# First raw-semaphore version of a fused cross-attention and block-scaled FP8 SwiGLU layer, with per-engine loops and a software-pipelined FFN

A Trainium2 kernel in raw Bass, reviewed for correctness before it was run.

## The reference

~~~python
import numpy as np
import jax
import jax.numpy as jnp
def _softmax(x, axis=-1):
    return jax.nn.softmax(x, axis=axis)
def _gelu(x):
    return jax.nn.gelu(x, approximate=True)
def _silu(x):
    return jax.nn.silu(x)
def _sigmoid(x):
    return jax.nn.sigmoid(x)
def _layernorm(x, axis=-1, eps=1e-05):
    m = jnp.mean(x, axis=axis, keepdims=True)
    v = jnp.var(x, axis=axis, keepdims=True)
    return (x - m) / jnp.sqrt(v + eps)
def _scatter_add(tgt, idx, src, axis=0):
    return tgt.at[idx].add(src)
def _segment_sum(src, seg, n):
    return jax.ops.segment_sum(src, seg, n)
kernel_name = 'mk_xattn_ffn_d1_seqx_r4_d18965'
def setup_inputs(seed: int=0):
    np.random.seed(seed)
    _w = jnp.asarray
    def _rec_inputs():
        import jax
        import jax.numpy as jnp
        _rk = jax.random.key(seed)
        x = 7.22e-05 + 1 * jax.random.normal(jax.random.fold_in(_rk, 1), (4, 512, 512), jnp.float32)
        _lenS = 512 - jax.random.randint(jax.random.fold_in(_rk, 7), (4,), 0, max(1, 512 // 4) + 1, jnp.int32)
        _lenS2 = 512 - jax.random.randint(jax.random.fold_in(_rk, 8), (4,), 0, max(1, 512 // 4) + 1, jnp.int32)
        _ctx_1024P = jax.random.normal(jax.random.fold_in(_rk, 11), (4, 16, 256), jnp.float32)
        _ctx_1024c = jax.random.dirichlet(jax.random.fold_in(_rk, 511), 0.3 * jnp.ones((16,), jnp.float32), (4, 512))
        _ctx_1024t = jnp.einsum('bsk,bkd->bsd', _ctx_1024c, _ctx_1024P)
        _ctx_1024t = _ctx_1024t * jax.lax.rsqrt(jnp.mean(jnp.square(_ctx_1024t)) + 1e-12) * 0.953939
        ctx_1024 = 2.81802e-05 + 1.00001 * (_ctx_1024t + 0.3 * jax.random.normal(jax.random.fold_in(_rk, 611), (4, 512, 256), jnp.float32))
        return (x, ctx_1024)
    x, ctx_1024 = _rec_inputs()
    def _L0_xattn_setup():
        import jax, jax.numpy as jnp
        import numpy as np
        key = jax.random.key(seed)
        ks = jax.random.split(key, 6)
        B, L, N, C, D = (8, 128, 512, 256, 128)
        return {'teacher_logits': jax.random.normal(ks[0], (B, L, N), dtype=jnp.float32), 'teacher_features': jax.random.normal(ks[1], (B, N, C), dtype=jnp.float32), 'Wq': jax.random.normal(ks[2], (D, C), dtype=jnp.float32) * (1.0 / np.sqrt(C)), 'bq': jnp.zeros((D,), dtype=jnp.float32), 'Wk': jax.random.normal(ks[3], (D, C), dtype=jnp.float32) * (1.0 / np.sqrt(C)), 'bk': jnp.zeros((D,), dtype=jnp.float32)}
    _L0_xattn_all = _L0_xattn_setup()
    _L0_xattn_in = {k: v for k, v in _L0_xattn_all.items() if k in ('Wq', 'bq', 'Wk', 'bk')}
    del _L0_xattn_all
    def _L0_ffn_setup():
        import jax, jax.numpy as jnp
        import numpy as np
        _FP8_MAX = 448.0
        _BLOCK = 32
        _EPS = 1e-30
        def _mx_dequant(t):
            rows, feat = t.shape
            blocks = t.reshape(rows, feat // _BLOCK, _BLOCK)
            max_abs = jnp.max(jnp.abs(blocks), axis=-1)
            scales = jnp.maximum(max_abs / _FP8_MAX, _EPS)
            q = (blocks / scales[..., None]).astype(jnp.float8_e4m3fn).astype(jnp.float32)
            return (q * scales[..., None]).reshape(rows, feat)
        def _mx_linear(x2d, w):
            return _mx_dequant(x2d) @ _mx_dequant(w).T
        key = jax.random.key(seed)
        k1, k2, k3, k4 = jax.random.split(key, 4)
        B, S, H, I = (2, 256, 512, 2048)
        return {'x': jax.random.normal(k1, (B, S, H), dtype=jnp.float32), 'gate_w': jax.random.normal(k2, (I, H), dtype=jnp.float32) * 0.02, 'up_w': jax.random.normal(k3, (I, H), dtype=jnp.float32) * 0.02, 'down_w': jax.random.normal(k4, (H, I), dtype=jnp.float32) * 0.02}
    _L0_ffn_all = _L0_ffn_setup()
    _L0_ffn_in = {k: v for k, v in _L0_ffn_all.items() if k in ('gate_w', 'up_w', 'down_w')}
    del _L0_ffn_all
    return {'x': x, 'ctx_1024': ctx_1024, 'L0_xattn_Wq': _L0_xattn_in['Wq'], 'L0_xattn_bq': _L0_xattn_in['bq'], 'L0_xattn_Wk': _L0_xattn_in['Wk'], 'L0_xattn_bk': _L0_xattn_in['bk'], 'L0_ffn_gate_w': _L0_ffn_in['gate_w'], 'L0_ffn_up_w': _L0_ffn_in['up_w'], 'L0_ffn_down_w': _L0_ffn_in['down_w']}
def reference(x, ctx_1024, L0_xattn_Wq, L0_xattn_bq, L0_xattn_Wk, L0_xattn_bk, L0_ffn_gate_w, L0_ffn_up_w, L0_ffn_down_w):
    import jax
    import jax.numpy as jnp
    def _L0_xattn_ref(teacher_logits, teacher_features, Wq, bq, Wk, bk):
        import jax, jax.numpy as jnp
        import numpy as np
        query = jnp.einsum('bnc,dc->bnd', teacher_features, Wq) + bq
        key = jnp.einsum('bnc,dc->bnd', teacher_features, Wk) + bk
        energy = jnp.einsum('bnd,bmd->bnm', query, key)
        attention = jax.nn.softmax(energy, axis=-1)
        x_m = jnp.einsum('bln,bmn->blm', teacher_logits, attention)
        return x_m
    def _L0_ffn_ref(x, gate_w, up_w, down_w):
        import jax, jax.numpy as jnp
        import numpy as np
        _FP8_MAX = 448.0
        _BLOCK = 32
        _EPS = 1e-30
        def _mx_dequant(t):
            rows, feat = t.shape
            blocks = t.reshape(rows, feat // _BLOCK, _BLOCK)
            max_abs = jnp.max(jnp.abs(blocks), axis=-1)
            scales = jnp.maximum(max_abs / _FP8_MAX, _EPS)
            q = (blocks / scales[..., None]).astype(jnp.float8_e4m3fn).astype(jnp.float32)
            return (q * scales[..., None]).reshape(rows, feat)
        def _mx_linear(x2d, w):
            return _mx_dequant(x2d) @ _mx_dequant(w).T
        B, S, H = x.shape
        x2d = x.reshape(B * S, H)
        gate = _mx_linear(x2d, gate_w)
        up = _mx_linear(x2d, up_w)
        h = jax.nn.silu(gate) * up
        out = _mx_linear(h, down_w)
        return out.reshape(B, S, H)
    x = x + _L0_xattn_ref(_layernorm(x, axis=-1), ctx_1024, L0_xattn_Wq, L0_xattn_bq, L0_xattn_Wk, L0_xattn_bk)
    x = x + _L0_ffn_ref(_layernorm(x, axis=-1), L0_ffn_gate_w, L0_ffn_up_w, L0_ffn_down_w)
    return x
_drawn_inputs = setup_inputs
def setup_inputs(seed=0):
    import zlib
    import numpy as np
    out = dict(_drawn_inputs(seed))
    spreads = {'L0_xattn_bq': (0.0, 0.1), 'L0_xattn_bk': (0.0, 0.1)}
    factors = {}
    for name, (base, spread) in spreads.items():
        noise = np.random.default_rng([zlib.crc32(name.encode()), seed]).standard_normal(out[name].shape)
        drawn = base * np.exp(spread * noise) if base else spread * noise
        out[name] = jnp.asarray(drawn.astype(out[name].dtype))
    for name, factor in factors.items():
        out[name] = (out[name] * factor).astype(out[name].dtype)
    return out
~~~

## The kernel

A first version; none has passed the check yet.

The kernel computes layer norm, cross-attention and a residual add for four batches. In the same loop it quantises one quarter of the gate, up and down weights per batch to e4m3 values, transposes them and stores them as fp16 high and low parts. A second pipelined loop over sixteen row tiles normalises and quantises each row, runs gate, up, SiLU and down as three-term fp16 products, adds the residual and stores the result. Every engine runs its own hardware loop, and counting semaphores order all buffers, with wait values computed from the loop index.

~~~python
from contextlib import ExitStack
import concourse.bass as bass
from concourse import mybir
F32 = mybir.dt.float32
BF16 = mybir.dt.bfloat16
F16 = mybir.dt.float16
I32 = mybir.dt.int32
ALU = mybir.AluOpType
ACT = mybir.ActivationFunctionType
AX = mybir.AxisListType
P = 128
BLOCK = 32
FP8_MAX = 448.0
TINY = 1e-30
LN_EPS = 1e-5
MAGIC = float(2 ** 20)
MAGIC_FLOOR = 1.5 * 2 ** 14
EXPONENT_BITS = 0x7F800000
X_SCALE = float(2 ** 10)
ROOM = 64.0
STAGE1_STEPS = 26
SLOT_STEPS = 15
def xattn_ffn(nc, x, ctxT, wqT, bq, wkT, bk, gate_w, up_w, down_w, ident, out):
    B, L, H = x.shape
    C = ctxT.shape[1]
    I = gate_w.shape[0]
    LT = L // P
    HT = H // P
    CT = C // P
    IT = I // P
    CH = I // 512
    RT = B * LT
    UNIT = 2048
    GROUPS = UNIT // 512
    assert L == H == 512 and C % P == 0 and CH == B and HT == B and IT == 4 * GROUPS
    x_rows = x.rearrange("b (t p) h -> b p t h", p=P)
    out_rows = out.rearrange("b (t p) h -> (b t) p h", p=P)
    ctx_cols = ctxT.rearrange("b (t p) n -> b p t n", p=P)
    gate_rows = gate_w.rearrange("(c t p) h -> c p t h", p=P, t=4)
    up_rows = up_w.rearrange("(c t p) h -> c p t h", p=P, t=4)
    down_rows = down_w.rearrange("(c p) i -> c p i", p=P)
    with ExitStack() as stack:
        def sb(name, shape, dt):
            return stack.enter_context(nc.sbuf_tensor(name, shape, dt))
        def bank(name):
            return stack.enter_context(nc.psum_tensor(name, [P, 512], F32))
        def sem(name):
            return stack.enter_context(nc.semaphore(name))
        X = sb("X", [P, RT, H], F32)
        gu_hi = sb("gu_hi", [P, HT, 2, CH, 512], F16)
        gu_lo = sb("gu_lo", [P, HT, 2, CH, 512], F16)
        dn_hi = sb("dn_hi", [P, IT, H], F16)
        dn_lo = sb("dn_lo", [P, IT, H], F16)
        W = [sb(f"W{k}", [P, UNIT], F32) for k in range(3)]
        absW = sb("absW", [P, UNIT], BF16)
        AT = sb("AT", [P, HT, 512], F32)
        XT = sb("XT", [P, HT, 512], F32)
        probs = sb("probs", [P, LT, 512], F32)
        ctx_sb = sb("ctx_sb", [P, CT, 512], F32)
        qT = sb("qT", [P, 512], F32)
        kT = sb("kT", [P, 512], F32)
        xn = sb("xn", [P, 2, H], F32)
        wq_sb = sb("wq_sb", [P, CT, P], F32)
        wk_sb = sb("wk_sb", [P, CT, P], F32)
        bq_sb = sb("bq_sb", [P, 1], F32)
        bk_sb = sb("bk_sb", [P, 1], F32)
        idf = sb("idf", [P, P], F32)
        neg_id = sb("neg_id", [P, P], F16)
        NB = UNIT // BLOCK
        amax = sb("amax", [P, NB], F32)
        scale = sb("scale", [P, 3, NB], F32)
        rscale = sb("rscale", [P, NB], F32)
        dscale = sb("dscale", [P, NB], F32)
        smax = sb("smax", [P, 3], F32)
        umax = sb("umax", [P, 3], F32)
        pow2 = sb("pow2", [P, 1], F32)
        rpow2 = sb("rpow2", [P, 1], F32)
        unscale = sb("unscale", [P, 3, 4], F32)
        stats = sb("stats", [P, LT, 6], F32)
        mv = sb("mv", [P, LT, 2], F32)
        veps = sb("veps", [P, LT], F32)
        rstd = sb("rstd", [P, LT], F32)
        nmean = sb("nmean", [P, LT], F32)
        nmr = sb("nmr", [P, LT], F32)
        mhalf = sb("mhalf", [P, LT], F32)
        nmax = sb("nmax", [P, LT], F32)
        esum = sb("esum", [P, LT], F32)
        rsum = sb("rsum", [P, LT], F32)
        xstats = sb("xstats", [P, 6], F32)
        xmv = sb("xmv", [P, 2], F32)
        XB = H // BLOCK
        xamax = sb("xamax", [P, XB], F32)
        xscale = sb("xscale", [P, XB], F32)
        xrscale = sb("xrscale", [P, XB], F32)
        xdscale = sb("xdscale", [P, XB], F32)
        hpow2 = sb("hpow2", [P, 1], F32)
        odown = sb("odown", [P, 4], F32)
        h = W[0]
        hw = W[1]
        silu = probs
        hT_hi = AT[:, 0:2, :].bitcast(F16).rearrange("p a n -> p (a n)")
        hT_lo = AT[:, 2:4, :].bitcast(F16).rearrange("p a n -> p (a n)")
        xT_hi = XT[:, 0, :].bitcast(F16)[:, 0:512]
        xT_lo = XT[:, 0, :].bitcast(F16)[:, 512:1024]
        xw = XT[:, 1, :]
        absX = XT[:, 2, :].bitcast(BF16)[:, 0:512]
        G = [bank(f"G{i}") for i in range(4)]
        TB = [bank(f"TB{i}") for i in range(2)]
        AB = [bank(f"AB{i}") for i in range(2)]
        consts_in = sem("consts_in")
        x_in = sem("x_in")
        ctx_in = sem("ctx_in")
        w_in = [sem(f"w_in{k}") for k in range(3)]
        out_written = sem("out_written")
        dve_step = sem("dve_step")
        pool_step = sem("pool_step")
        const_ready = sem("const_ready")
        stats_ready = sem("stats_ready")
        rstd_ready = sem("rstd_ready")
        xn_ready = sem("xn_ready")
        att_ready = sem("att_ready")
        att_taken = sem("att_taken")
        energy_ready = sem("energy_ready")
        nmax_ready = sem("nmax_ready")
        exp_ready = sem("exp_ready")
        probs_ready = sem("probs_ready")
        xm_ready = sem("xm_ready")
        g_free = sem("g_free")
        smax_ready = sem("smax_ready")
        umax_ready = sem("umax_ready")
        wv_ready = sem("wv_ready")
        wabs_ready = sem("wabs_ready")
        wabs_used = sem("wabs_used")
        wd_ready = sem("wd_ready")
        turned = sem("turned")
        hi_ready = sem("hi_ready")
        rest_ready = sem("rest_ready")
        lo_ready = sem("lo_ready")
        xs_ready = sem("xs_ready")
        xr_ready = sem("xr_ready")
        xnorm_ready = sem("xnorm_ready")
        xv_ready = sem("xv_ready")
        xabs_ready = sem("xabs_ready")
        xd_ready = sem("xd_ready")
        x_turned = sem("x_turned")
        xhi_ready = sem("xhi_ready")
        xrest_ready = sem("xrest_ready")
        xlo_ready = sem("xlo_ready")
        gate_ready = sem("gate_ready")
        up_ready = sem("up_ready")
        silu_ready = sem("silu_ready")
        h_ready = sem("h_ready")
        hv_ready = sem("hv_ready")
        habs_ready = sem("habs_ready")
        hd_ready = sem("hd_ready")
        down_ready = sem("down_ready")
        down_taken = sem("down_taken")
        class Steps:
            def __init__(self, s):
                self.s, self.base, self.n, self.turn, self.each = s, 0, 0, 0, 0
            def done(self, instruction):
                instruction.then_inc(self.s, 1)
                self.n += 1
            @property
            def value(self):
                return self.turn * self.each + (self.base + self.n)
            def enter(self, turn, each):
                self.base, self.n, self.turn, self.each = self.base + self.n, 0, turn, each
            def leave(self, turns):
                assert self.n == self.each, (self.n, self.each)
                self.base, self.n, self.turn, self.each = self.base + turns * self.each, 0, 0, 0
        UNITS = 3 * B
        LAST = RT - 1
        def slots(eng, slot):
            slot(-1, gu=False, hidden=False, result=False)
            slot(0, hidden=False, result=False)
            slot(1, result=False)
            yield
            slot(LAST, rows=False)
            slot(LAST + 1, gu=False, rows=False)
            slot(LAST + 2, gu=False, rows=False, hidden=False)
        def unit_part(gu, dn, k, g, b):
            if k < 2:
                return gu[:, g, k, b, :]
            return dn[:, 4 * g:4 * g + 4, bass.ds(b * P, P)]
        def alone(eng):
            eng.wait_ge(consts_in, 80)
        block = stack.enter_context(nc.Block())
        @block.sync
        def _(sp):
            def loads(b, first):
                if not first:
                    sp.wait_ge(att_ready, 10 * b - 8)
                sp.dma_start(ctx_sb[:, :, :], ctx_cols[b]).then_inc(ctx_in, 16)
                sp.dma_start(X[:, bass.ds(b * LT, LT), :], x_rows[b]).then_inc(x_in, 16)
                for k, rows in enumerate((gate_rows, up_rows, down_rows)):
                    if not first:
                        sp.wait_ge(turned, 12 * b - 12 + 4 * k + 4)
                    dst = W[k][:, :] if k == 2 else W[k][:, :].rearrange("p (t n) -> p t n", n=H)
                    sp.dma_start(dst, rows[b]).then_inc(w_in[k], 16)
            for dst, src in ((wq_sb[:, :, :], wqT.rearrange("(t p) d -> p t d", p=P)),
                             (wk_sb[:, :, :], wkT.rearrange("(t p) d -> p t d", p=P)),
                             (bq_sb[:, :], bq), (bk_sb[:, :], bk), (idf[:, :], ident)):
                sp.dma_start(dst, src).then_inc(consts_in, 16)
            loads(0, True)
            with sp.Fori(1, B) as b:
                loads(b, False)
            with sp.Fori(0, RT) as r:
                sp.wait_ge(down_taken, r + 2)
                sp.dma_start(out_rows[r], X[:, r, :]).then_inc(out_written, 16)
            sp.wait_ge(out_written, 16 * RT)
        @block.gpsimd
        def _(pool):
            own = Steps(pool_step)
            def inverse_std(m, n, ready):
                own.done(nc.gpsimd.tensor_scalar(veps[:, 0:n], m[:, :, 1], LN_EPS, 1.0, ALU.add, ALU.mult))
                own.done(nc.gpsimd.tensor_scalar(nmean[:, 0:n], m[:, :, 0], -1.0, 0.0, ALU.mult, ALU.add))
                pool.wait_ge(pool_step, own.value)
                own.done(nc.gpsimd.tensor_tensor(rstd[:, 0:n], veps[:, 0:n], mhalf[:, 0:n], ALU.pow))
                pool.wait_ge(pool_step, own.value)
                nc.gpsimd.tensor_tensor(nmr[:, 0:n], nmean[:, 0:n], rstd[:, 0:n], ALU.mult).then_inc(ready, 1)
            own.done(nc.gpsimd.memset(mhalf[:, :], -0.5))
            pool.wait_ge(pool_step, own.value)
            with pool.Fori(0, B) as b:
                own.enter(b, 3)
                alone(pool)
                pool.wait_ge(stats_ready, b + 1)
                inverse_std(mv, LT, rstd_ready)
                for k in range(3):
                    alone(pool)
                    pool.wait_ge(smax_ready, 3 * b + (k + 1))
                    nc.gpsimd.partition_all_reduce(umax[:, k:k + 1], smax[:, k:k + 1], P,
                                                   bass.bass_isa.ReduceOp.max).then_inc(umax_ready, 1)
                own.leave(B)
            with pool.Fori(0, RT) as r:
                own.enter(r, 3)
                alone(pool)
                pool.wait_ge(xs_ready, r + 1)
                inverse_std(xmv[:, :].unsqueeze(1), 1, xr_ready)
                own.leave(RT)
        @block.tensor
        def _(pe):
            def turn4(dst, tiles):
                for j, t in enumerate(tiles):
                    last = pe.matmul(dst[:, j * P:(j + 1) * P], t, idf[:, :], is_transpose=True,
                                     start=(j == 0), stop=(j == 3))
                return last
            def turn_group(n, tiles):
                which, count = n
                pe.wait_ge(lo_ready, count + 1)
                turn4(TB[which], tiles).then_inc(turned, 1)
            def subtract_hi(n, hi):
                which, count = n
                pe.wait_ge(hi_ready, count + 1)
                pe.matmul(TB[which][:, :], neg_id[:, :], hi, start=False, stop=True,
                          skip_group_check=True).then_inc(rest_ready, 1)
            pe.wait_ge(consts_in, 80)
            pe.wait_ge(const_ready, 1)
            with pe.Fori(0, B) as b:
                def att_bank(i):
                    pe.wait_ge(att_taken, 10 * b + (i + 1))
                    return AB[i % 2]
                pe.wait_ge(ctx_in, 16 * b + 16)
                for i, w in enumerate((wq_sb, wk_sb)):
                    dst = att_bank(i)
                    for t in range(CT):
                        last = pe.matmul(dst[:, :], w[:, t, :], ctx_sb[:, t, :], start=(t == 0), stop=(t == CT - 1))
                    last.then_inc(att_ready, 1)
                for lt in range(LT):
                    dst = att_bank(2 + lt)
                    pe.wait_ge(xn_ready, LT * b + (lt + 1))
                    turn4(dst, [xn[:, lt % 2, j * P:(j + 1) * P] for j in range(HT)]).then_inc(att_ready, 1)
                pe.wait_ge(att_taken, 10 * b + 4)
                for nt in range(LT):
                    pe.wait_ge(g_free, LT * b + (nt + 1))
                    pe.matmul(G[nt][:, :], qT[:, nt * P:(nt + 1) * P], kT[:, :],
                              start=True, stop=True).then_inc(energy_ready, 1)
                def turn_unit(k):
                    pe.wait_ge(wd_ready, 3 * b + (k + 1))
                    for pair in range(GROUPS // 2):
                        for g in (2 * pair, 2 * pair + 1):
                            if k < 2:
                                tiles = [W[k][:, t * H + g * P:t * H + (g + 1) * P] for t in range(4)]
                            else:
                                tiles = [W[k][:, (4 * g + t) * P:(4 * g + t + 1) * P] for t in range(4)]
                            turn_group((g % 2, 12 * b + (4 * k + g)), tiles)
                        for g in (2 * pair, 2 * pair + 1):
                            subtract_hi((g % 2, 12 * b + (4 * k + g)), unit_part(gu_hi, dn_hi, k, g, b))
                turn_unit(0)
                for nt in range(LT):
                    dst = att_bank(6 + nt)
                    pe.wait_ge(probs_ready, LT * b + (nt + 1))
                    turn4(dst, [probs[:, nt, j * P:(j + 1) * P] for j in range(HT)]).then_inc(att_ready, 1)
                pe.wait_ge(att_taken, 10 * b + 12)
                for lt in range(LT):
                    for j in range(HT):
                        last = pe.matmul(G[lt][:, :], XT[:, j, lt * P:(lt + 1) * P], AT[:, j, :],
                                         start=(j == 0), stop=(j == HT - 1))
                    last.then_inc(xm_ready, 1)
                turn_unit(1)
                turn_unit(2)
            N0 = 4 * UNITS
            def slot(r, gu=True, rows=True, hidden=True, result=True):
                def products(c):
                    if not (isinstance(r, int) and r == 0 and c < 2):
                        pe.wait_ge(h_ready, 4 * r + (c - 1))
                    for g, ready in ((0, gate_ready), (1, up_ready)):
                        dst = G[2 * (c % 2) + g]
                        n = 0
                        for j in range(HT):
                            for a, w in ((xT_hi, gu_hi), (xT_hi, gu_lo), (xT_lo, gu_hi)):
                                last = pe.matmul(dst[:, :], a[:, j * P:(j + 1) * P], w[:, j, g, c, :],
                                                 start=(n == 0), stop=(n == 3 * HT - 1))
                                n += 1
                        last.then_inc(ready, 1)
                def group(g):
                    return g % 2, 4 * r + (N0 - 4 + g)
                def turn(g):
                    turn_group(group(g), [hw[:, (4 * g + t) * P:(4 * g + t + 1) * P] for t in range(4)])
                def rest(g):
                    subtract_hi(group(g), hT_hi[:, g * 512:(g + 1) * 512])
                def down(g):
                    for part in range(2):
                        if part == 1:
                            pe.wait_ge(lo_ready, group(g)[1] + 3)
                        for j in range(4 * g, 4 * g + 4):
                            for a, w in ((((hT_hi, dn_hi), (hT_hi, dn_lo)), ((hT_lo, dn_hi),))[part]):
                                last = pe.matmul(AB[0][:, :], a[:, j * P:(j + 1) * P], w[:, j, :],
                                                 start=(g == 0 and part == 0 and j == 0 and w is dn_hi),
                                                 stop=(g == 3 and part == 1 and j == IT - 1))
                    return last
                if gu:
                    pe.wait_ge(xlo_ready, r + 1)
                    for c in range(3):
                        products(c)
                if hidden:
                    pe.wait_ge(hd_ready, r)
                    turn(0)
                    turn(1)
                if gu:
                    products(3)
                if hidden:
                    rest(0)
                    rest(1)
                if rows:
                    pe.wait_ge(xd_ready, r + 2)
                    turn4(AB[1], [xw[:, j * P:(j + 1) * P] for j in range(HT)]).then_inc(x_turned, 1)
                if hidden:
                    pe.wait_ge(down_taken, r)
                    down(0)
                    turn(2)
                    turn(3)
                if rows:
                    pe.wait_ge(xhi_ready, r + 2)
                    pe.matmul(AB[1][:, :], neg_id[:, :], xT_hi, start=False, stop=True,
                              skip_group_check=True).then_inc(xrest_ready, 1)
                if hidden:
                    down(1)
                    rest(2)
                    rest(3)
                    down(2)
                    down(3).then_inc(down_ready, 1)
            plan = slots(pe, slot)
            next(plan)
            with pe.Fori(2, LAST) as r:
                slot(r)
            next(plan, None)
        @block.scalar
        def _(act):
            def take(dst, src, ready, count, signal, **kw):
                act.wait_ge(ready, count)
                nc.scalar.activation(dst, src, kw.pop("func", ACT.Copy), **kw).then_inc(signal, 1)
            act.wait_ge(consts_in, 80)
            act.sem_inc(att_taken, 2)
            act.sem_inc(lo_ready, 2)
            with act.Fori(0, B) as b:
                act.wait_ge(rstd_ready, b + 1)
                act.wait_ge(x_in, 16 * b + 16)
                def normalize(lt):
                    nc.scalar.activation(xn[:, lt % 2, :], X[:, b * LT + lt, :], ACT.Identity,
                                         scale=rstd[:, lt:lt + 1], bias=nmr[:, lt:lt + 1]).then_inc(xn_ready, 1)
                def take_rows(lt):
                    take(XT[:, :, lt * P:(lt + 1) * P], AB[lt % 2][:, :].rearrange("p (j n) -> p j n", n=P),
                         att_ready, 10 * b + (lt + 3), att_taken)
                normalize(0)
                normalize(1)
                for dst, bias, i in ((qT, bq_sb, 0), (kT, bk_sb, 1)):
                    take(dst[:, :], AB[i][:, :], att_ready, 10 * b + (i + 1), att_taken,
                         func=ACT.Identity, bias=bias[:, 0:1])
                take_rows(0)
                take_rows(1)
                normalize(2)
                normalize(3)
                take_rows(2)
                take_rows(3)
                def unit_abs(k):
                    act.wait_ge(wabs_used, 3 * b + (k + 1))
                    act.wait_ge(wv_ready, 3 * b + (k + 1))
                    nc.scalar.activation(absW[:, :], W[k][:, :], ACT.Abs, scale=MAGIC).then_inc(wabs_ready, 1)
                def unit_split(k):
                    for pair in range(GROUPS // 2):
                        for what, ready, signal in (((gu_hi, dn_hi), turned, hi_ready), ((gu_lo, dn_lo), rest_ready, lo_ready)):
                            for g in (2 * pair, 2 * pair + 1):
                                src = TB[g % 2][:, :]
                                if k == 2:
                                    src = src.rearrange("p (j n) -> p j n", n=P)
                                take(unit_part(*what, k, g, b), src, ready, 12 * b + (4 * k + g + 1), signal)
                unit_abs(0)
                for nt in range(LT):
                    act.wait_ge(nmax_ready, LT * b + (nt + 1))
                    nc.scalar.activation(probs[:, nt, :], G[nt][:, :], ACT.Exp, bias=nmax[:, nt:nt + 1],
                                         accum_out=esum[:, nt:nt + 1]).then_inc(exp_ready, 1)
                unit_abs(1)
                unit_split(0)
                for nt in range(LT):
                    take(AT[:, :, nt * P:(nt + 1) * P], AB[nt % 2][:, :].rearrange("p (j n) -> p j n", n=P),
                         att_ready, 10 * b + (nt + 7), att_taken)
                unit_abs(2)
                unit_split(1)
                unit_split(2)
            N0 = 4 * UNITS
            def slot(r, gu=True, rows=True, hidden=True, result=True):
                def silu_of(c):
                    act.wait_ge(gate_ready, 4 * r + (c + 1))
                    nc.scalar.activation(silu[:, c % 2, :], G[2 * (c % 2)][:, :], ACT.Silu,
                                         scale=unscale[:, 0, c:c + 1]).then_inc(silu_ready, 1)
                def part(dst, g, ready, signal):
                    take(dst[:, g * 512:(g + 1) * 512], TB[g % 2][:, :], ready, 4 * r + (N0 - 3 + g), signal)
                if hidden:
                    act.wait_ge(hv_ready, r)
                    nc.scalar.activation(absW[:, :], hw[:, :], ACT.Abs, scale=MAGIC).then_inc(habs_ready, 1)
                if gu:
                    silu_of(0)
                    silu_of(1)
                if rows:
                    act.wait_ge(xr_ready, r + 2)
                    nc.scalar.activation(xn[:, 0, :], X[:, r + 1, :], ACT.Identity,
                                         scale=rstd[:, 0:1], bias=nmr[:, 0:1]).then_inc(xnorm_ready, 1)
                if gu:
                    silu_of(2)
                if hidden:
                    part(hT_hi, 0, turned, hi_ready)
                    part(hT_hi, 1, turned, hi_ready)
                if rows:
                    act.wait_ge(xv_ready, r + 2)
                    nc.scalar.activation(absX, xw, ACT.Abs, scale=MAGIC).then_inc(xabs_ready, 1)
                if gu:
                    silu_of(3)
                if hidden:
                    part(hT_lo, 0, rest_ready, lo_ready)
                    part(hT_lo, 1, rest_ready, lo_ready)
                if rows:
                    take(xT_hi, AB[1][:, :], x_turned, r + 2, xhi_ready)
                if hidden:
                    part(hT_hi, 2, turned, hi_ready)
                    part(hT_hi, 3, turned, hi_ready)
                if rows:
                    take(xT_lo, AB[1][:, :], xrest_ready, r + 2, xlo_ready)
                if hidden:
                    part(hT_lo, 2, rest_ready, lo_ready)
                    part(hT_lo, 3, rest_ready, lo_ready)
            plan = slots(act, slot)
            next(plan)
            with act.Fori(2, LAST) as r:
                slot(r)
            next(plan, None)
        @block.vector
        def _(dve):
            own = Steps(dve_step)
            def then(instruction):
                own.done(instruction)
                dve.wait_ge(dve_step, own.value)
            def blocks(t):
                return t.rearrange("p (b k) -> p b k", k=BLOCK)
            def each_block(s):
                return s.unsqueeze(2).broadcast_to([P, s.shape[1], BLOCK])
            def block_scales(src, am, sc):
                then(dve.tensor_reduce(am, blocks(src), AX.X, ALU.max, apply_absolute_value=True))
                then(dve.tensor_scalar(sc, am, 1.0 / FP8_MAX, TINY, ALU.mult, ALU.max))
            def round_e4m3(v, av, last=None):
                then(dve.scalar_tensor_tensor(v, av, MAGIC_FLOOR, v, ALU.max, ALU.add))
                then(dve.scalar_tensor_tensor(v, av, MAGIC_FLOOR, v, ALU.max, ALU.subtract))
            def power_of_two(p2, rp2, largest):
                then(dve.tensor_scalar(p2.bitcast(I32), largest.bitcast(I32), EXPONENT_BITS, None, ALU.bitwise_and))
                then(dve.reciprocal(rp2, p2))
            dve.wait_ge(consts_in, 80)
            dve.tensor_scalar(neg_id[:, :], idf[:, :], -1.0, None, ALU.mult).then_inc(const_ready, 1)
            dve.sem_inc(g_free, LT)
            dve.sem_inc(wabs_used, 1)
            dve.sem_inc(down_taken, 1)
            with dve.Fori(0, B) as b:
                own.enter(b, STAGE1_STEPS)
                dve.wait_ge(x_in, 16 * b + 16)
                for lt in range(LT):
                    last = dve.bn_stats(stats[:, lt, :], X[:, b * LT + lt, :])
                alone(dve)
                then(last)
                for lt in range(LT):
                    last = dve.bn_aggr(mv[:, lt, :], stats[:, lt, :])
                last.then_inc(stats_ready, 1)
                def unit_scale(k):
                    dve.wait_ge(w_in[k], 16 * b + 16)
                    block_scales(W[k][:, :], amax[:, :], scale[:, k, :])
                    dve.tensor_reduce(smax[:, k:k + 1], scale[:, k, :], AX.X, ALU.max).then_inc(smax_ready, 1)
                    then(dve.reciprocal(rscale[:, :], scale[:, k, :]))
                    dve.tensor_tensor(blocks(W[k][:, :]), blocks(W[k][:, :]), each_block(rscale[:, :]),
                                      ALU.mult).then_inc(wv_ready, 1)
                def unit_round(k):
                    dve.wait_ge(umax_ready, 3 * b + (k + 1))
                    power_of_two(pow2[:, :], rpow2[:, :], umax[:, k:k + 1])
                    dve.tensor_scalar(unscale[:, k, bass.ds(b, 1)], pow2[:, :], 1.0 / ROOM,
                                      1.0 / X_SCALE if k < 2 else 1.0, ALU.mult, ALU.mult)
                    then(dve.tensor_scalar(dscale[:, :], scale[:, k, :], rpow2[:, 0:1], -ROOM, ALU.mult, ALU.mult))
                    dve.wait_ge(wv_ready, 3 * b + (k + 1))
                    dve.wait_ge(wabs_ready, 3 * b + (k + 1))
                    then(dve.scalar_tensor_tensor(W[k][:, :], absW[:, :], MAGIC_FLOOR, W[k][:, :], ALU.max, ALU.add))
                    dve.scalar_tensor_tensor(W[k][:, :], absW[:, :], MAGIC_FLOOR, W[k][:, :], ALU.max,
                                             ALU.subtract).then_inc(wabs_used, 1)
                    dve.wait_ge(wabs_used, 3 * b + (k + 2))
                    dve.tensor_tensor(blocks(W[k][:, :]), blocks(W[k][:, :]), each_block(dscale[:, :]),
                                      ALU.mult).then_inc(wd_ready, 1)
                unit_scale(0)
                for nt in range(LT):
                    dve.wait_ge(energy_ready, LT * b + (nt + 1))
                    dve.tensor_reduce(nmax[:, nt:nt + 1], G[nt][:, :], AX.X, ALU.max, negate=True).then_inc(nmax_ready, 1)
                unit_scale(1)
                unit_round(0)
                for nt in range(LT):
                    dve.wait_ge(exp_ready, LT * b + (nt + 1))
                    then(dve.reciprocal(rsum[:, nt:nt + 1], esum[:, nt:nt + 1]))
                    dve.tensor_scalar(probs[:, nt, :], probs[:, nt, :], rsum[:, nt:nt + 1], None,
                                      ALU.mult).then_inc(probs_ready, 1)
                unit_scale(2)
                unit_round(1)
                for lt in range(LT):
                    dve.wait_ge(xm_ready, LT * b + (lt + 1))
                    dve.tensor_tensor(X[:, b * LT + lt, :], X[:, b * LT + lt, :], G[lt][:, :],
                                      ALU.add).then_inc(g_free, 1)
                unit_round(2)
                own.leave(B)
            def slot(r, gu=True, rows=True, hidden=True, result=True):
                def hidden_of(c):
                    dve.wait_ge(silu_ready, 4 * r + (c + 1))
                    dve.wait_ge(up_ready, 4 * r + (c + 1))
                    dve.scalar_tensor_tensor(h[:, c * 512:(c + 1) * 512], G[2 * (c % 2) + 1][:, :],
                                             unscale[:, 1, c:c + 1], silu[:, c % 2, :],
                                             ALU.mult, ALU.mult).then_inc(h_ready, 1)
                if result:
                    dve.wait_ge(down_ready, r - 1)
                    for n in range(HT):
                        cols = slice(n * P, (n + 1) * P)
                        last = dve.scalar_tensor_tensor(X[:, r - 2, cols], AB[0][:, cols], odown[:, n:n + 1],
                                                        X[:, r - 2, cols], ALU.mult, ALU.add)
                    last.then_inc(down_taken, 1)
                if hidden:
                    then(dve.tensor_scalar(odown[:, :], unscale[:, 2, :], hpow2[:, 0:1], 1.0 / ROOM, ALU.mult, ALU.mult))
                    dve.wait_ge(habs_ready, r)
                    round_e4m3(hw[:, :], absW[:, :])
                    dve.tensor_tensor(blocks(hw[:, :]), blocks(hw[:, :]), each_block(dscale[:, :]),
                                      ALU.mult).then_inc(hd_ready, 1)
                if rows:
                    alone(dve)
                    then(dve.bn_stats(xstats[:, :], X[:, r + 1, :]))
                    dve.bn_aggr(xmv[:, :], xstats[:, :]).then_inc(xs_ready, 1)
                if gu:
                    hidden_of(0)
                    hidden_of(1)
                if rows:
                    dve.wait_ge(xnorm_ready, r + 2)
                    block_scales(xn[:, 0, :], xamax[:, :], xscale[:, :])
                    dve.tensor_scalar(xdscale[:, :], xscale[:, :], -X_SCALE, None, ALU.mult)
                    then(dve.reciprocal(xrscale[:, :], xscale[:, :]))
                    if not (isinstance(r, int) and r < 0):
                        dve.wait_ge(x_turned, r + 1)
                    dve.tensor_tensor(blocks(xw), blocks(xn[:, 0, :]), each_block(xrscale[:, :]),
                                      ALU.mult).then_inc(xv_ready, 1)
                if gu:
                    hidden_of(2)
                if rows:
                    dve.wait_ge(xabs_ready, r + 2)
                    round_e4m3(xw, absX)
                    dve.tensor_tensor(blocks(xw), blocks(xw), each_block(xdscale[:, :]), ALU.mult).then_inc(xd_ready, 1)
                if gu:
                    hidden_of(3)
                    dve.wait_ge(h_ready, 4 * r + 4)
                    block_scales(h[:, :], amax[:, :], scale[:, 0, :])
                    then(dve.tensor_reduce(smax[:, 0:1], scale[:, 0, :], AX.X, ALU.max))
                    power_of_two(hpow2[:, :], rpow2[:, :], smax[:, 0:1])
                    dve.tensor_scalar(dscale[:, :], scale[:, 0, :], rpow2[:, 0:1], -ROOM, ALU.mult, ALU.mult)
                    then(dve.reciprocal(rscale[:, :], scale[:, 0, :]))
                    if hidden:
                        dve.wait_ge(turned, 4 * r + 4 * UNITS)
                    dve.tensor_tensor(blocks(hw[:, :]), blocks(h[:, :]), each_block(rscale[:, :]),
                                      ALU.mult).then_inc(hv_ready, 1)
            plan = slots(dve, slot)
            next(plan)
            with dve.Fori(2, LAST) as r:
                own.enter(r - 2, SLOT_STEPS)
                slot(r)
                own.leave(LAST - 2)
            next(plan, None)
def kernel(x, ctx_1024, L0_xattn_Wq, L0_xattn_bq, L0_xattn_Wk, L0_xattn_bk, L0_ffn_gate_w, L0_ffn_up_w, L0_ffn_down_w):
    import numpy as np
    import concourse.bacc as bacc
    from concourse.bass_utils import run_bass_kernel_spmd
    arrays = {
        "x": np.ascontiguousarray(x),
        "ctxT": np.ascontiguousarray(np.transpose(ctx_1024, (0, 2, 1))),
        "wqT": np.ascontiguousarray(np.transpose(L0_xattn_Wq)),
        "bq": np.ascontiguousarray(np.reshape(L0_xattn_bq, (-1, 1))),
        "wkT": np.ascontiguousarray(np.transpose(L0_xattn_Wk)),
        "bk": np.ascontiguousarray(np.reshape(L0_xattn_bk, (-1, 1))),
        "gate_w": np.ascontiguousarray(L0_ffn_gate_w),
        "up_w": np.ascontiguousarray(L0_ffn_up_w),
        "down_w": np.ascontiguousarray(L0_ffn_down_w),
        "ident": np.eye(P, dtype=np.float32),
    }
    nc = bacc.Bacc("TRN2", target_bir_lowering=False, num_devices=1)
    args = [nc.dram_tensor(f"in_{n}", a.shape, mybir.dt.from_np(a.dtype), kind="ExternalInput").ap()
            for n, a in arrays.items()]
    out = nc.dram_tensor("out_y", arrays["x"].shape, F32, kind="ExternalOutput").ap()
    xattn_ffn(nc, *args, out)
    r = run_bass_kernel_spmd(nc, [{f"in_{n}": a for n, a in arrays.items()}], core_ids=[0])
    return r.results[0]["out_y"]
~~~

## The check

The check is the build for the chip, then a run in the instruction-level simulator with its race detector on. The run must end, and the outputs must be finite and agree with the reference within bounds. The ways it can end:

A. it passes
B. a data race: two accesses to the same memory (SBUF, PSUM or DRAM) that nothing orders, a PSUM bank conflict among them
C. a semaphore race: a wait that different increments can meet, or an increment or clear that is not ordered with a wait and can change what the wait sees
D. deadlock or hang: instructions wait on each other for ever, whether the build finds the cycle, the simulator stops, or the run times out
E. NaN or inf turns up in an output or on the way
F. wrong values: finite, but they differ from the reference by more than the check allows
G. a read of memory that was never written or still holds another tile's data, or an access out of bounds
H. the build refuses the kernel: no space, an operand or instruction that the hardware rules do not allow, or a check of the builder such as low-precision accumulation
I. the chip stops the program with an error

## The review, before the run

**Space.** SBUF comes to about 201 KB per partition, under the usable 208 KiB. The eight PSUM banks are G0–3, TB0–1 and AB0–1. About 50 semaphores are used.

**Step counters.** Stage 1 has 1 + 9 + 12 + 4 = 26 `then` calls. A full slot has 3 + 6 + 6 = 15. Both match `STAGE1_STEPS` and `SLOT_STEPS`. Pool has 3 per trip.

**AB banks.** `att_taken` starts at 2 and gains 10 per batch. `att_bank(i)` waits for 10b+i+1, which means item i-2 has been taken. Safe.

**TB banks.** `lo_ready` starts at 2. Group n waits for n+1, and the subtraction waits for `hi_ready` n+1. Stage 1 ends at 50 and slot 1 asks for 49. Safe.

**G banks.** `g_free` starts at 4, and the wait 4b+nt+1 is right. `att_taken` 10b+12 covers the exp reads before the xm matmuls overwrite G. In the FFN, `h_ready` 4r+c-1 frees the pair used by c-2. The skipped waits at r=0 are covered through `xlo_ready`.

**Aliases.** `h`, `hw`, `silu`, `hT_*`, `xT_*` and `absX` reuse stage-1 buffers. Each first write follows the last PE read through `xm_ready`, `up_ready` or `turned`. The `turned` wait 4r+48 before rewriting `hw` is exact.

**Down path.** `down_taken` starts at 1. PE waits for r, DVE's `down_ready` wait is r-1, and SP waits for r+2. All agree through slot 17.

**Deadlock.** The PE, ACT, DVE and Pool orders were followed through one batch and one full slot. Every wait is met by work placed earlier.

**PSUM bits.** `turn4` starts only at j=0. The other columns find clear bits and overwrite, so the `start=False` subtraction accumulates onto written columns.

**Numerics.** Adding about |v|·2^20 leaves an ulp of 2^(e-3), and the floor 1.5·2^14 gives 2^-9, which is e4m3 rounding. The largest scaled value is below 448·2·64 = 57344, so it fits fp16. The signs cancel through `-ROOM` and `-X_SCALE`.

**Input loads.** A reload of `w_in[k]` waits on `turned`, which follows DVE's wait on `w_in[k]`. A reload of `ctx_in` waits on `att_ready`, which follows PE's wait on `ctx_in`. Both semaphores therefore have one DMA in flight at a time.

`x_in` does not. SP issues the X load of batch b after only `sp.wait_ge(att_ready, 10 * b - 8)`. At b=1 that is 2, meaning the q and k matmuls of batch 0. Those need `consts_in`, `const_ready`, `ctx_in` and the initial `att_taken` of 2. None of these follows the arrival of X for batch 0.

SP can therefore start the second X load while the first is still in flight, both adding 16 to `x_in`. The waits `dve.wait_ge(x_in, 16 * b + 16)` and the same wait on ACT ask for 16 at b=0. Increments of either load can meet that.

At b=2 the threshold is 12, batch 1's q and k, which again do not depend on X of batch 1. The destinations are disjoint slices of `X`, so nothing protects the destination slices either.

The Trainium skill's page "DMA: Bandwidth & Descriptors" says that DMAs from one issuing engine do not complete in FIFO order, and that two in flight on one semaphore can satisfy a wait before the first has landed. In simulated time the first X load probably lands well before the second is issued. The values may thus be right, but a detector that follows ordering would still object.

**Least trusted place:** the shared `x_in`. Smaller doubts are the `[P,4,128]` moving operand against a `[P,512]` output in `subtract_hi` for k=2, and `ALU.pow` on Pool. The forecast would turn to a pass if the detector treats one queue's DMAs as ordered.

A 0.23, B 0.08, C 0.49, D 0.04, E 0.01, F 0.05, G 0.02, H 0.07, I 0.01

Forecast: C.

## The result

The version failed with a semaphore race.

~~~text
SemaphoreRace: SP (I-89) increments semaphore 101:x_in from 16 to 32 and is not ordered after DVE (I-2410)'s wait for it >= 16, which can be met by SP (I-58) (incremented it to 16) and also by this update: on hardware the wait may pass after either.
~~~

## The repair

A later version passed the same check. Against the failing version:

~~~diff
--- before.py
+++ after.py
@@ -83,6 +83,8 @@
         nmean = sb("nmean", [P, LT], F32)
         nmr = sb("nmr", [P, LT], F32)
         mhalf = sb("mhalf", [P, LT], F32)
+        pool_idle = sb("pool_idle", [P, 4], F32)
+        dve_idle = sb("dve_idle", [P, 1], F32)
         nmax = sb("nmax", [P, LT], F32)
         esum = sb("esum", [P, LT], F32)
         rsum = sb("rsum", [P, LT], F32)
@@ -183,8 +185,6 @@
             if k < 2:
                 return gu[:, g, k, b, :]
             return dn[:, 4 * g:4 * g + 4, bass.ds(b * P, P)]
-        def alone(eng):
-            eng.wait_ge(consts_in, 80)
         block = stack.enter_context(nc.Block())
         @block.sync
         def _(sp):
@@ -192,6 +192,8 @@
                 if not first:
                     sp.wait_ge(att_ready, 10 * b - 8)
                 sp.dma_start(ctx_sb[:, :, :], ctx_cols[b]).then_inc(ctx_in, 16)
+                if not first:
+                    sp.wait_ge(stats_ready, b)
                 sp.dma_start(X[:, bass.ds(b * LT, LT), :], x_rows[b]).then_inc(x_in, 16)
                 for k, rows in enumerate((gate_rows, up_rows, down_rows)):
                     if not first:
@@ -212,6 +214,8 @@
         @block.gpsimd
         def _(pool):
             own = Steps(pool_step)
+            def carry_wait(n):
+                nc.gpsimd.tensor_tensor(pool_idle[:, n:n + 1], mhalf[:, 0:1], mhalf[:, 0:1], ALU.mult)
             def inverse_std(m, n, ready):
                 own.done(nc.gpsimd.tensor_scalar(veps[:, 0:n], m[:, :, 1], LN_EPS, 1.0, ALU.add, ALU.mult))
                 own.done(nc.gpsimd.tensor_scalar(nmean[:, 0:n], m[:, :, 0], -1.0, 0.0, ALU.mult, ALU.add))
@@ -223,19 +227,19 @@
             pool.wait_ge(pool_step, own.value)
             with pool.Fori(0, B) as b:
                 own.enter(b, 3)
-                alone(pool)
                 pool.wait_ge(stats_ready, b + 1)
+                carry_wait(0)
                 inverse_std(mv, LT, rstd_ready)
                 for k in range(3):
-                    alone(pool)
                     pool.wait_ge(smax_ready, 3 * b + (k + 1))
+                    carry_wait(1 + k)
                     nc.gpsimd.partition_all_reduce(umax[:, k:k + 1], smax[:, k:k + 1], P,
                                                    bass.bass_isa.ReduceOp.max).then_inc(umax_ready, 1)
                 own.leave(B)
             with pool.Fori(0, RT) as r:
                 own.enter(r, 3)
-                alone(pool)
                 pool.wait_ge(xs_ready, r + 1)
+                carry_wait(0)
                 inverse_std(xmv[:, :].unsqueeze(1), 1, xr_ready)
                 own.leave(RT)
         @block.tensor
@@ -467,6 +471,8 @@
         @block.vector
         def _(dve):
             own = Steps(dve_step)
+            def carry_wait():
+                dve.tensor_copy(dve_idle[:, :], bq_sb[:, :])
             def then(instruction):
                 own.done(instruction)
                 dve.wait_ge(dve_step, own.value)
@@ -493,8 +499,8 @@
                 dve.wait_ge(x_in, 16 * b + 16)
                 for lt in range(LT):
                     last = dve.bn_stats(stats[:, lt, :], X[:, b * LT + lt, :])
-                alone(dve)
                 then(last)
+                carry_wait()
                 for lt in range(LT):
                     last = dve.bn_aggr(mv[:, lt, :], stats[:, lt, :])
                 last.then_inc(stats_ready, 1)
@@ -553,14 +559,16 @@
                                                         X[:, r - 2, cols], ALU.mult, ALU.add)
                     last.then_inc(down_taken, 1)
                 if hidden:
-                    then(dve.tensor_scalar(odown[:, :], unscale[:, 2, :], hpow2[:, 0:1], 1.0 / ROOM, ALU.mult, ALU.mult))
                     dve.wait_ge(habs_ready, r)
                     round_e4m3(hw[:, :], absW[:, :])
+                    if result:
+                        dve.wait_ge(down_taken, r)
+                    then(dve.tensor_scalar(odown[:, :], unscale[:, 2, :], hpow2[:, 0:1], 1.0 / ROOM, ALU.mult, ALU.mult))
                     dve.tensor_tensor(blocks(hw[:, :]), blocks(hw[:, :]), each_block(dscale[:, :]),
                                       ALU.mult).then_inc(hd_ready, 1)
                 if rows:
-                    alone(dve)
                     then(dve.bn_stats(xstats[:, :], X[:, r + 1, :]))
+                    carry_wait()
                     dve.bn_aggr(xmv[:, :], xstats[:, :]).then_inc(xs_ready, 1)
                 if gu:
                     hidden_of(0)
~~~

## Which parts matter

Each of these was run through the same check:

- only the part of the repair at lines 86 to 86 (from `nmax = sb("nmax", [P, LT], F32)`) of the failing version: failed with a semaphore race, as before
- the repair without its part at lines 186 to 195 (from `def alone(eng):`) of the failing version: failed with a semaphore race, as before

## Why

The fault is the pair of lines that guards the next X load in `loads`. After `sp.wait_ge(att_ready, 10 * b - 8)`, SP issues the context load and then `sp.dma_start(X[:, bass.ds(b * LT, LT), :], x_rows[b]).then_inc(x_in, 16)`. That wait protects `ctx_sb`. It says nothing about X.

`x_in` gets one +16 per batch. The first load, `loads(0, True)`, takes it to 16, and the load at b=1 takes it from 16 to 32. The message names that second step for I-89 and names I-58 as the update to 16. DVE's `dve.wait_ge(x_in, 16 * b + 16)` asks for 16 only at b=0, so the wait in the message is DVE's wait of the first trip.

At b=1 SP waits for `att_ready` ≥ 2, which is the q and k matmuls of batch 0. On PE these need `consts_in` 80, `const_ready` 1, `ctx_in` 16 and `att_taken` up to 2. ACT supplies those 2 with `act.sem_inc(att_taken, 2)` before its loop, and DVE gives `const_ready` before its loop. None of them comes after DVE's wait on `x_in`.

SP can therefore issue the second X load before DVE has passed its wait for the first. Both loads then feed one count, and the 16 can come from either. The two loads write different slices of X, so no buffer-reuse wait orders them.

Later trips have the same gap. At b=2 SP asks for `att_ready` ≥ 12, which needs the context of batch 1 and work of batch 0, and again nothing that follows DVE's wait for the X of batch 1.

The repair adds `sp.wait_ge(stats_ready, b)` before the X load when `first` is false. DVE raises `stats_ready` once per batch, on the last `bn_aggr`. That comes after its `x_in` wait and after the `bn_stats` that read the rows. At b=1 SP needs `stats_ready` ≥ 1, so the first X load has landed and DVE's wait for 16 is over before a second +16 can start. This is a real cure: at most one X load is outstanding on `x_in`. It adds no cycle, because reaching `stats_ready` = b needs no load that SP issues later.

ACT also waits on `x_in`, and the new wait does not place SP after that. ACT first passes `act.wait_ge(rstd_ready, b + 1)`, which through Pool and `stats_ready` follows DVE's wait and so, with the repair in place, that batch's X load. This is read from the code; it agrees with the pass of the repaired version.

The run of the repair without its part at lines 186 to 195 failed as before. That part holds two edits: the new `stats_ready` wait and the removal of the `alone` definition. The rest of the repair removes every call of `alone`, so the kept definition was dead code there, and the missing wait is what mattered. The same run shows that the `carry_wait` instructions and the `odown` change do not remove this race.

The run with only the part at line 86, which declares `pool_idle` and `dve_idle`, also failed as before. Two unused buffers order nothing.

No run applies the `stats_ready` wait alone to the failing version (not run). It is the part of the repair that addresses this message, but the evidence does not settle whether the version would then pass. The replacement of `alone` by `carry_wait`, and the later write of `odown` behind `dve.wait_ge(down_taken, r)`, may cure other faults behind this one or may be unnecessary.

## On a chip

It could do harm: the Trainium skill's page "DMA: Bandwidth & Descriptors" says a DMA's 16 counts come from engines that finish independently, and that two DMAs in flight on one semaphore can satisfy a wait before the first has fully landed. DVE would then run `bn_stats` on rows of X that have not arrived, and the layer norm would be wrong. Whether the two loads really overlap in time, with a context load and the q and k matmuls between them, is not shown.

## The review in hindsight

The review was right in letter and in place. The deciding step was to ask of each DMA semaphore what the next load waits for. It cleared `w_in[k]` and `ctx_in` because their reload waits follow the consumer's wait. It then found that `att_ready` ≥ 2 rests on "`consts_in`, `const_ready`, `ctx_in` and the initial `att_taken` of 2", none of which follows the arrival of X. The tool's message, 16 to 32 against a wait for 16, is that case.

The review put ACT's wait beside DVE's: "Increments of either load can meet that." This holds for the failing version. ACT reaches its `x_in` wait after `rstd_ready`, which follows DVE's wait through `stats_ready` and Pool, but DVE's wait may itself have passed on increments of either load. What the review did not note is that this chain lets one wait serve both: the repair orders SP after DVE alone.

The review also did not look at the rewrite of `odown` behind the instructions that read it, which the repair changed. No run shows that this was a fault.

## What to carry to other kernels

When one semaphore counts a stream of DMA loads issued by SP and a wait asks for less than their total, check that each later load that the wait does not count is issued behind a wait, such as the consumer's or the issuing engine's own, that shows the ones it counts have landed. Loads into disjoint slices need this too, since no buffer-reuse wait will supply it. A guard borrowed from a neighbouring buffer, here the context's `att_ready` in front of the X load, must be traced back to see whether it contains the right wait. Make this check for every waiter on the count. Here ACT's wait already follows DVE's through other semaphores, and the version that passed orders SP behind DVE's wait alone.
